# Reordering the vector engine's per-slot work: the softmax reciprocal, its widening, the output read and the LayerNorm apply are spread between the eight masked-max instructions

A Trainium2 kernel in raw Bass, reviewed for correctness before it was run.

## The reference

~~~python
import numpy as np
import jax
import jax.numpy as jnp
def _softmax(x, axis=-1):
    return jax.nn.softmax(x, axis=axis)
def _gelu(x):
    return jax.nn.gelu(x, approximate=True)
def _silu(x):
    return jax.nn.silu(x)
def _sigmoid(x):
    return jax.nn.sigmoid(x)
def _layernorm(x, axis=-1, eps=1e-05):
    m = jnp.mean(x, axis=axis, keepdims=True)
    v = jnp.var(x, axis=axis, keepdims=True)
    return (x - m) / jnp.sqrt(v + eps)
def _scatter_add(tgt, idx, src, axis=0):
    return tgt.at[idx].add(src)
def _segment_sum(src, seg, n):
    return jax.ops.segment_sum(src, seg, n)
kernel_name = 'mk_adj_preln_d2_adj_r2_e9e8a5'
def setup_inputs(seed: int=0):
    np.random.seed(seed)
    _w = jnp.asarray
    def _rec_inputs():
        import jax
        import jax.numpy as jnp
        _gk = jax.random.key(seed)
        x = 7.34e-05 + 1 * jax.random.normal(jax.random.fold_in(_gk, 1), (64, 128, 256), jnp.float32)
        _a = jax.random.bernoulli(jax.random.fold_in(_gk, 2), 0.0625, (128, 128))
        _a = jnp.logical_or(_a, jnp.swapaxes(_a, -1, -2))
        _a = jnp.logical_or(_a, jnp.eye(128, dtype=bool))
        _af = _a.astype(jnp.float32)
        adj = _af
        return (x, adj)
    x, adj = _rec_inputs()
    def _L0_gnn_setup():
        import jax, jax.numpy as jnp
        import numpy as np
        B, N, D, H = (16, 1025, 256, 8)
        LN_EPS = 1e-05
        def _make_mask(key, n):
            n_proto = n - 1
            adj = jax.random.bernoulli(key, 0.03, (n_proto, n_proto)).astype(jnp.float32)
            adj = jnp.clip(adj + adj.T + jnp.eye(n_proto, dtype=jnp.float32), 0.0, 1.0)
            mask = jnp.zeros((n, n), dtype=jnp.float32)
            mask = mask.at[0, :].set(1.0).at[:, 0].set(1.0)
            mask = mask.at[1:, 1:].set(adj)
            return mask
        key = jax.random.key(seed)
        ks = jax.random.split(key, 7)
        s = 1.0 / np.sqrt(D)
        return {'x': jax.random.normal(ks[0], (B, N, D), dtype=jnp.float32), 'w_qkv': jax.random.uniform(ks[1], (D, 3 * D), dtype=jnp.float32, minval=-s, maxval=s), 'w_proj': jax.random.uniform(ks[2], (D, D), dtype=jnp.float32, minval=-s, maxval=s), 'b_proj': jnp.zeros((D,), dtype=jnp.float32), 'ln_gamma': jnp.ones((D,), dtype=jnp.float32), 'ln_beta': jnp.zeros((D,), dtype=jnp.float32), 'attn_mask': _make_mask(ks[3], N)}
    _L0_gnn_all = _L0_gnn_setup()
    _L0_gnn_in = {k: v for k, v in _L0_gnn_all.items() if k in ('w_qkv', 'w_proj', 'b_proj', 'ln_gamma', 'ln_beta')}
    del _L0_gnn_all
    def _L1_gnn_setup():
        import jax, jax.numpy as jnp
        import numpy as np
        B, N, D, H = (4, 1024, 256, 8)
        HD = D // H
        key = jax.random.key(seed)
        ks = jax.random.split(key, 10)
        x = jax.random.normal(ks[0], (B, N, D), dtype=jnp.float32)
        adj = (jax.random.uniform(ks[1], (N, N)) < 0.1).astype(jnp.float32)
        s = 1.0 / np.sqrt(D)
        Wq = jax.random.normal(ks[2], (D, D), dtype=jnp.float32) * s
        Wk = jax.random.normal(ks[3], (D, D), dtype=jnp.float32) * s
        Wv = jax.random.normal(ks[4], (D, D), dtype=jnp.float32) * s
        Wo = jax.random.normal(ks[5], (D, D), dtype=jnp.float32) * s
        bq = jnp.zeros((D,), jnp.float32)
        bk = jnp.zeros((D,), jnp.float32)
        bv = jnp.zeros((D,), jnp.float32)
        bo = jnp.zeros((D,), jnp.float32)
        return {'x': x, 'adj': adj, 'Wq': Wq, 'bq': bq, 'Wk': Wk, 'bk': bk, 'Wv': Wv, 'bv': bv, 'Wo': Wo, 'bo': bo}
    _L1_gnn_all = _L1_gnn_setup()
    _L1_gnn_in = {k: v for k, v in _L1_gnn_all.items() if k in ('Wq', 'bq', 'Wk', 'bk', 'Wv', 'bv', 'Wo', 'bo')}
    del _L1_gnn_all
    return {'x': x, 'adj': adj, 'L0_gnn_w_qkv': _L0_gnn_in['w_qkv'], 'L0_gnn_w_proj': _L0_gnn_in['w_proj'], 'L0_gnn_b_proj': _L0_gnn_in['b_proj'], 'L0_gnn_ln_gamma': _L0_gnn_in['ln_gamma'], 'L0_gnn_ln_beta': _L0_gnn_in['ln_beta'], 'L1_gnn_Wq': _L1_gnn_in['Wq'], 'L1_gnn_bq': _L1_gnn_in['bq'], 'L1_gnn_Wk': _L1_gnn_in['Wk'], 'L1_gnn_bk': _L1_gnn_in['bk'], 'L1_gnn_Wv': _L1_gnn_in['Wv'], 'L1_gnn_bv': _L1_gnn_in['bv'], 'L1_gnn_Wo': _L1_gnn_in['Wo'], 'L1_gnn_bo': _L1_gnn_in['bo']}
def reference(x, adj, L0_gnn_w_qkv, L0_gnn_w_proj, L0_gnn_b_proj, L0_gnn_ln_gamma, L0_gnn_ln_beta, L1_gnn_Wq, L1_gnn_bq, L1_gnn_Wk, L1_gnn_bk, L1_gnn_Wv, L1_gnn_bv, L1_gnn_Wo, L1_gnn_bo):
    import jax
    import jax.numpy as jnp
    def _L0_gnn_ref(x, w_qkv, w_proj, b_proj, ln_gamma, ln_beta, attn_mask):
        import jax, jax.numpy as jnp
        import numpy as np
        B, N, D, H = (16, 1025, 256, 8)
        LN_EPS = 1e-05
        def _make_mask(key, n):
            n_proto = n - 1
            adj = jax.random.bernoulli(key, 0.03, (n_proto, n_proto)).astype(jnp.float32)
            adj = jnp.clip(adj + adj.T + jnp.eye(n_proto, dtype=jnp.float32), 0.0, 1.0)
            mask = jnp.zeros((n, n), dtype=jnp.float32)
            mask = mask.at[0, :].set(1.0).at[:, 0].set(1.0)
            mask = mask.at[1:, 1:].set(adj)
            return mask
        b, n, d = x.shape
        hd = d // H
        scale = hd ** (-0.5)
        qkv = (x @ w_qkv).reshape(b, n, 3, H, hd).transpose(2, 0, 3, 1, 4)
        q, k, v = (qkv[0], qkv[1], qkv[2])
        attn = jnp.einsum('bhnd,bhmd->bhnm', q, k) * scale
        attn = jnp.where(attn_mask[None, None] == 0, -jnp.inf, attn)
        attn = jax.nn.softmax(attn, axis=-1)
        o = jnp.einsum('bhnm,bhmd->bhnd', attn, v).transpose(0, 2, 1, 3).reshape(b, n, d)
        o = o @ w_proj + b_proj
        mu = jnp.mean(o, axis=-1, keepdims=True)
        var = jnp.mean(jnp.square(o - mu), axis=-1, keepdims=True)
        ln = (o - mu) * jax.lax.rsqrt(var + LN_EPS) * ln_gamma + ln_beta
        return o + ln
    def _L1_gnn_ref(x, adj, Wq, bq, Wk, bk, Wv, bv, Wo, bo):
        import jax, jax.numpy as jnp
        import numpy as np
        B, N, D, H = (4, 1024, 256, 8)
        HD = D // H
        b, n, d = x.shape
        q = (x @ Wq + bq).reshape(b, n, H, HD)
        k = (x @ Wk + bk).reshape(b, n, H, HD)
        v = (x @ Wv + bv).reshape(b, n, H, HD)
        scores = jnp.einsum('bqhd,bkhd->bhqk', q, k) / jnp.sqrt(jnp.float32(HD))
        scores = scores + (1.0 - adj)[None, None, :, :] * -1000000000.0
        attn = jax.nn.softmax(scores, axis=-1)
        out = jnp.einsum('bhqk,bkhd->bqhd', attn, v).reshape(b, n, d)
        return out @ Wo + bo
    h = jnp.maximum(_layernorm(x, axis=-1), 0.0)
    x = x + _L0_gnn_ref(h, L0_gnn_w_qkv, L0_gnn_w_proj, L0_gnn_b_proj, L0_gnn_ln_gamma, L0_gnn_ln_beta, adj)
    h = jnp.maximum(_layernorm(x, axis=-1), 0.0)
    x = x + _L1_gnn_ref(h, adj, L1_gnn_Wq, L1_gnn_bq, L1_gnn_Wk, L1_gnn_bk, L1_gnn_Wv, L1_gnn_bv, L1_gnn_Wo, L1_gnn_bo)
    return x
_drawn_inputs = setup_inputs
def setup_inputs(seed=0):
    import zlib
    import numpy as np
    out = dict(_drawn_inputs(seed))
    spreads = {'L0_gnn_b_proj': (0.0, 0.1),
     'L0_gnn_ln_gamma': (1.0, 0.2),
     'L0_gnn_ln_beta': (0.0, 0.1),
     'L1_gnn_bq': (0.0, 0.8),
     'L1_gnn_bk': (0.0, 0.8),
     'L1_gnn_bv': (0.0, 0.1),
     'L1_gnn_bo': (0.0, 0.1)}
    factors = {'L1_gnn_Wq': 3.035, 'L1_gnn_Wk': 2.884}
    for name, (base, spread) in spreads.items():
        noise = np.random.default_rng([zlib.crc32(name.encode()), seed]).standard_normal(out[name].shape)
        drawn = base * np.exp(spread * noise) if base else spread * noise
        out[name] = jnp.asarray(drawn.astype(out[name].dtype))
    for name, factor in factors.items():
        out[name] = (out[name] * factor).astype(out[name].dtype)
    return out
~~~

## The kernel before

This version passed the check below.

~~~python
import concourse.bass as bass
from concourse import mybir
from contextlib import ExitStack
fp32 = mybir.dt.float32
fp32r = mybir.dt.float32r
ALU = mybir.AluOpType
ACT = mybir.ActivationFunctionType
BATCHES, TOK, D, HEADS = 64, 128, 256, 8
HD = D // HEADS
KC = D // 128
QUADS = 128 // HD
G = 4
GROUPS = BATCHES // G
UNITS = 2 * BATCHES
SLOTS = 8
LN_EPS = 1e-5
SCALE = float(HD) ** -0.5
MASKED_FIRST = 1e30
MASKED_SECOND = 1e9
UNIT_OF_SLOT = [(stream, b) for stream in "AB" for b in range(G)]
PIECES = [[("V", "B", i), ("T", "A", i), ("QK", "B", i)] for i in range(G)] + \
         [[("V", "A", i), ("T", "B", i), ("QK", "A", i)] for i in range(G)]
OUT_AFTER = 5
TAIL_AFTER, COPIES_AFTER = 4, 6
X_MID_SLOTS = (3, 4, 5, 6)
X_BETA_SLOTS = (5, 6, 7, 7)
FIRST_PIECES = [("T", "A", b) for b in range(G)] + [(k, "A", i) for i in range(G) for k in ("QK", "V")]
def wait_apart(engine, semaphore, value, passed):
    engine.wait_ge(semaphore, value)
    engine.sem_inc(passed, 1)
class Pass:
    def __init__(self, g, a=True, b=True, ahead=True, load=True):
        self.g, self.a, self.b, self.ahead, self.load = g, a, b, ahead, load
        self.first, self.last = not b, not a
    def active(self, slot):
        return self.a if UNIT_OF_SLOT[slot][0] == "A" else self.b
    def unit(self, slot):
        before = sum(self.active(s) for s in range(slot))
        if self.first:
            return before
        if self.last:
            return UNITS - G + before
        return self.g * SLOTS - G + before
    def pieces(self, slot):
        out = []
        for kind, stream, i in PIECES[slot]:
            if stream == "A" and self.ahead:
                out.append((kind, stream, i, self.g + 1))
            if stream == "B" and kind == "T" and self.a:
                out.append((kind, stream, i, self.g))
            if stream == "B" and kind != "T" and self.b:
                out.append((kind, stream, i, self.g - 1))
        return out
    def piece(self, slot, kind):
        for its_kind, stream, i, group in self.pieces(slot):
            if its_kind == kind:
                return stream, i, group
    def before(self, slot, back):
        at = slot - back
        if at >= 0:
            if not self.active(at):
                return None
            stream, b = UNIT_OF_SLOT[at]
            return stream, b, (self.g if stream == "A" else self.g - 1), self.unit(at)
        if isinstance(self.g, int) and self.g < 2:
            return None
        return "B", G + at, self.g - 2, self.unit(0) + at
HEAD_ORDER = [q + QUADS * c for q in range(QUADS) for c in range(KC)]
LAST = [("B", b, GROUPS - 1, UNITS - G + b) for b in (G - 2, G - 1)]
def each_slot(engine, slot_of):
    for slot in range(SLOTS):
        slot_of(Pass(0, b=False), slot)
    for slot in range(2):
        slot_of(Pass(1), slot)
    with engine.Fori(1, GROUPS - 2) as g:
        for slot in range(2, SLOTS):
            slot_of(Pass(g), slot)
        for slot in range(2):
            slot_of(Pass(g + 1), slot)
    for slot in range(2, SLOTS):
        slot_of(Pass(GROUPS - 2, load=False), slot)
    for slot in range(SLOTS):
        slot_of(Pass(GROUPS - 1, ahead=False, load=False), slot)
    for slot in range(SLOTS):
        slot_of(Pass(GROUPS, a=False, ahead=False, load=False), slot)
def unit_of_b(b, group):
    return (group + 1) * SLOTS - G + UNIT_OF_SLOT.index(("B", b))
def gnn_stack_kernel(nc, x, adj, w_qkv, w_proj, b_proj, ln_gamma, ln_beta,
                     Wq, bq, Wk, bk, Wv, bv, Wo, bo, out):
    ctx = ExitStack()
    with ctx:
        def sb(name, shape, dt=fp32):
            return ctx.enter_context(nc.sbuf_tensor(name, shape, dt))
        def bank(name):
            return ctx.enter_context(nc.psum_tensor(name, [128, 512], fp32))
        def sem(name):
            return ctx.enter_context(nc.semaphore(name))
        def per_stream(name):
            return {"A": sem(name + "_a"), "B": sem(name + "_b")}
        w_in = {s: sb(f"w_in_{s}", [128, KC, 3 * D]) for s in "AB"}
        w_hi = {s: sb(f"w_hi_{s}", [128, KC, 3 * D], fp32r) for s in "AB"}
        w_lo = {s: sb(f"w_lo_{s}", [128, KC, 3 * D], fp32r) for s in "AB"}
        w_out = {s: sb(f"w_out_{s}", [128, KC, D]) for s in "AB"}
        w_out_hi = {s: sb(f"w_out_hi_{s}", [128, KC, D], fp32r) for s in "AB"}
        w_out_lo = {s: sb(f"w_out_lo_{s}", [128, KC, D], fp32r) for s in "AB"}
        adjacency = sb("adjacency", [TOK, TOK])
        penalty = {s: sb(f"penalty_{s}", [TOK, TOK]) for s in "AB"}
        ident = sb("ident", [128, 128])
        gamma_row = sb("gamma_row", [128, D])
        beta_row = sb("beta_row", [128, D])
        bproj_row = sb("bproj_row", [128, D])
        bo_row = sb("bo_row", [128, D])
        bqk_col = sb("bqk_col", [128, 2 * KC])
        bv_col = sb("bv_col", [128, KC])
        bv_wide = sb("bv_wide", [128, KC, 128])
        eps_col = sb("eps_col", [128, G])
        power_col = sb("power_col", [128, G])
        x_in = sb("x_in", [TOK, G, D])
        x_beta = sb("x_beta", [TOK, G, D])
        normed = {s: sb(f"normed_{s}", [TOK, G, D]) for s in "AB"}
        hT_hi = {s: sb(f"hT_hi_{s}", [128, KC, G * TOK], fp32r) for s in "AB"}
        hT_lo = {s: sb(f"hT_lo_{s}", [128, KC, G * TOK], fp32r) for s in "AB"}
        qkT = {s: sb(f"qkT_{s}", [128, 2 * KC, G * TOK]) for s in "AB"}
        v = {s: sb(f"v_{s}", [TOK, G, D]) for s in "AB"}
        attn_out = sb("attn_out", [TOK, G, D])
        attn_ln = sb("attn_ln", [TOK, G, D])
        x_mid = sb("x_mid", [TOK, G, D])
        x_mid_bias = sb("x_mid_bias", [TOK, G, D])
        y = sb("y", [TOK, G, D])
        moments = {s: sb(f"moments_{s}", [TOK, G, 6]) for s in "ABO"}
        mean_var = {s: sb(f"mean_var_{s}", [TOK, G, 2]) for s in "ABO"}
        var_eps = {s: sb(f"var_eps_{s}", [TOK, G]) for s in "ABO"}
        rstd = {s: sb(f"rstd_{s}", [TOK, G]) for s in "ABO"}
        neg_scores = sb("neg_scores", [TOK, HEADS, TOK])
        neg_max = sb("neg_max", [TOK, HEADS])
        probs = [sb(f"probs{i}", [TOK, HEADS, TOK]) for i in range(2)]
        row_sum = sb("row_sum", [TOK, HEADS])
        recip = sb("recip", [TOK, HEADS])
        recip_wide = sb("recip_wide", [TOK, HEADS, HD])
        probsT = sb("probsT", [TOK, HEADS, TOK])
        recipT = sb("recipT", [128, KC, TOK])
        oT = sb("oT", [128, KC, TOK])
        oT_hi = sb("oT_hi", [128, KC, TOK], fp32r)
        oT_lo = sb("oT_lo", [128, KC, TOK], fp32r)
        head_bank = [bank(f"head_bank{j}") for j in range(QUADS)]
        half_bank = [bank(f"half_bank{j}") for j in range(2)]
        recip_out_bank = bank("recip_out_bank")
        oT_bank = bank("oT_bank")
        scores_ps = [head_bank[h % QUADS][:, (h // QUADS) * TOK:(h // QUADS + 1) * TOK] for h in range(HEADS)]
        rT_ps, out_ps, oT_ps = recip_out_bank[:, 0:256], recip_out_bank[:, 256:512], oT_bank[:, 0:256]
        s_w_in, s_w_out = per_stream("w_in_loaded"), per_stream("w_out_loaded")
        s_rows, s_cols, s_adj = sem("rows_loaded"), sem("cols_loaded"), sem("adj_loaded")
        s_load = [sem(f"x_loaded{b}") for b in range(G)]
        s_store = [sem(f"y_stored{b}") for b in range(G)]
        s_pool_const, s_dve_const, s_bias_mm = sem("pool_consts"), sem("dve_consts"), sem("bias_product")
        s_w_hi, s_w_lo = per_stream("w_hi_blocks"), per_stream("w_lo_blocks")
        s_scores, s_pT, s_rT = sem("scores_done"), sem("probsT_halves_done"), sem("recipT_done")
        s_pv, s_out = sem("pv_done"), sem("out_done")
        s_T, s_V, s_QK = per_stream("hT_done"), per_stream("v_done"), per_stream("qk_done")
        s_T_hi, s_T_sb = per_stream("hT_hi_copied"), per_stream("hT_lo_copied")
        s_V_sb, s_QK_sb = per_stream("v_copied"), per_stream("qk_copied")
        s_pT_sb = [sem("probsT_low_copied"), sem("probsT_high_copied")]
        s_rT_sb, s_oT_sb, s_out_read = sem("recipT_copied"), sem("oT_scaled"), sem("out_read")
        s_oT_hi, s_oT_lo = sem("oT_hi_done"), sem("oT_lo_done")
        s_passed_dve, s_passed_sp = sem("dve_waits_passed"), sem("sp_waits_passed")
        s_negmax, s_exp, s_recip = sem("masked_with_max"), sem("exp_done"), sem("recip_done")
        s_recip_wide = sem("recip_widened")
        s_moments = {s: sem(f"moments_done_{s}") for s in "ABO"}
        s_stats = {s: sem(f"stats_done_{s}") for s in "ABO"}
        s_vareps = {s: sem(f"vareps_done_{s}") for s in "ABO"}
        s_rstd = {s: sem(f"rstd_done_{s}") for s in "ABO"}
        s_norm = {s: sem(f"normed_{s}") for s in "ABO"}
        s_mid_part = sem("x_mid_parts")
        s_mid, s_mid_bias = sem("x_mid_done"), sem("x_mid_bias_done")
        s_xbeta = sem("x_beta_done")
        block = ctx.enter_context(nc.Block())
        DVE_CONSTS = 4
        @block.sync
        def _(sp):
            def load_x(b, group):
                sp.dma_start(x_in[:, b, :], x[group * G + b, :, :]).then_inc(s_load[b], 16)
            def row(target, source):
                sp.dma_start(target[:], source.rearrange("(a n) -> a n", a=1).broadcast_to([128, D])).then_inc(s_rows, 16)
            sp.dma_start(w_in["A"][:], w_qkv.rearrange("(c p) n -> p c n", p=128)).then_inc(s_w_in["A"], 16)
            for b in range(G):
                load_x(b, 0)
            sp.dma_start(adjacency[:], adj).then_inc(s_adj, 16)
            for i, w in enumerate((Wq, Wk, Wv)):
                sp.dma_start(w_in["B"][:, :, i * D:(i + 1) * D],
                             w.rearrange("(c p) n -> p c n", p=128)).then_inc(s_w_in["B"], 16)
            sp.dma_start(w_out["B"][:], Wo.rearrange("(c p) n -> p c n", p=128)).then_inc(s_w_out["B"], 16)
            with nc.allow_non_contiguous_dma(reason="bias columns, 256 floats each"):
                for t, col in ((bqk_col[:, 0:KC], bq), (bqk_col[:, KC:2 * KC], bk), (bv_col[:], bv)):
                    sp.dma_start(t, col.rearrange("(c p) -> p c", p=128)).then_inc(s_cols, 16)
            for t, source in ((bo_row, bo), (beta_row, ln_beta), (gamma_row, ln_gamma), (bproj_row, b_proj)):
                row(t, source)
            sp.dma_start(w_out["A"][:], w_proj.rearrange("(c p) n -> p c n", p=128)).then_inc(s_w_out["A"], 16)
            for b in range(G):
                sp.sem_inc(s_store[b], 16)
            def next_x(b, group):
                wait_apart(sp, s_norm["A"], (group - 1) * G + b + 1, s_passed_sp)
                wait_apart(sp, s_xbeta, (group - 1) * G + b + 1, s_passed_sp)
                load_x(b, group)
            def store(unit):
                if unit is not None and unit[0] == "B":
                    _, b, group, n = unit
                    wait_apart(sp, s_out_read, n + 1, s_passed_sp)
                    sp.dma_start(out[group * G + b, :, :], y[:, b, :]).then_inc(s_store[b], 16)
            def slot_of(p, slot):
                if p.load and slot == SLOTS - 1:
                    for b in range(G):
                        next_x(b, p.g + 2)
                store(p.before(slot, 2))
            for b in range(G):
                next_x(b, 1)
            each_slot(sp, slot_of)
            for unit in LAST:
                store(unit)
            for b in range(G):
                sp.wait_ge(s_store[b], 16 * (GROUPS + 1))
        @block.gpsimd
        def _(pool):
            nc.gpsimd.memset(ident[:], 0.0).then_inc(s_pool_const, 1)
            nc.gpsimd.memset(eps_col[:], LN_EPS).then_inc(s_pool_const, 1)
            nc.gpsimd.memset(power_col[:], -0.5).then_inc(s_pool_const, 1)
            pool.wait_ge(s_pool_const, 3)
            nc.gpsimd.affine_select(out=ident[:], in_=ident[:], compare_op=ALU.not_equal, fill=1.0, base=0,
                                    pattern=[[-1, 128]], channel_multiplier=1).then_inc(s_pool_const, 1)
            def rstd_of(kind, b, group, n=1):
                pool.wait_ge(s_stats[kind], group * G + b + n)
                nc.gpsimd.tensor_tensor(var_eps[kind][:, b:b + n], mean_var[kind][:, b:b + n, 1],
                                        eps_col[:, 0:n], ALU.add).then_inc(s_vareps[kind], n)
                pool.wait_ge(s_vareps[kind], group * G + b + n)
                nc.gpsimd.tensor_tensor(rstd[kind][:, b:b + n], var_eps[kind][:, b:b + n],
                                        power_col[:, 0:n], ALU.pow).then_inc(s_rstd[kind], n)
            def x_beta_of(b, group):
                pool.wait_ge(s_load[b], (group + 1) * 16)
                if not (isinstance(group, int) and group == 0):
                    pool.wait_ge(s_mid, (group - 1) * G + b + 1)
                nc.gpsimd.tensor_tensor(x_beta[:, b, :], x_in[:, b, :], beta_row[:], ALU.add).then_inc(s_xbeta, 1)
            def x_mid_of(b, group):
                done = (group * G + b) * 2
                pool.wait_ge(s_norm["O"], group * G + b + 1)
                nc.gpsimd.tensor_tensor(attn_ln[:, b, :], attn_ln[:, b, :], gamma_row[:],
                                        ALU.mult).then_inc(s_mid_part, 1)
                pool.wait_ge(s_mid_part, done + 1)
                nc.gpsimd.tensor_tensor(attn_out[:, b, :], attn_out[:, b, :], attn_ln[:, b, :],
                                        ALU.add).then_inc(s_mid_part, 1)
                pool.wait_ge(s_mid_part, done + 2)
                pool.wait_ge(s_xbeta, group * G + b + 1)
                nc.gpsimd.tensor_tensor(x_mid[:, b, :], attn_out[:, b, :], x_beta[:, b, :],
                                        ALU.add).then_inc(s_mid, 1)
            def x_mid_bias_of(b, group):
                pool.wait_ge(s_mid, group * G + b + 1)
                if not (isinstance(group, int) and group == 0):
                    pool.wait_ge(s_out_read, unit_of_b(b, group - 1) + 1)
                nc.gpsimd.tensor_tensor(x_mid_bias[:, b, :], x_mid[:, b, :], bo_row[:],
                                        ALU.add).then_inc(s_mid_bias, 1)
            rstd_of("A", 0, 0, n=G)
            pool.wait_ge(s_rows, 16 * 4)
            for b in range(G):
                x_beta_of(b, 0)
            pool.wait_ge(s_cols, 16 * 3)
            nc.gpsimd.tensor_copy(bv_wide[:], bv_col[:].unsqueeze(2).to_broadcast([128, KC, 128])).then_inc(s_pool_const, 1)
            pool.wait_ge(s_dve_const, DVE_CONSTS)
            def slot_of(p, slot):
                if p.a and slot in X_MID_SLOTS:
                    rstd_of("O", X_MID_SLOTS.index(slot), p.g)
                if p.ahead and slot < G:
                    rstd_of("A", slot, p.g + 1)
                if p.a and slot >= G:
                    rstd_of("B", slot - G, p.g)
                if p.a and slot in X_MID_SLOTS:
                    x_mid_of(X_MID_SLOTS.index(slot), p.g)
                for b in range(G):
                    if p.ahead and slot == X_BETA_SLOTS[b]:
                        x_beta_of(b, p.g + 1)
                if slot == 7 and p.a:
                    x_mid_bias_of(0, p.g)
                if slot in (0, 1, 2) and p.b:
                    x_mid_bias_of(slot + 1, p.g - 1)
            each_slot(pool, slot_of)
        @block.tensor
        def _(pe):
            copied = {"T": s_T_sb, "V": s_V_sb, "QK": s_QK_sb}
            def transposed_h(stream, b, group, units):
                pe.wait_ge(s_norm[stream], group * G + b + 1)
                if units is not None:
                    pe.wait_ge(s_negmax, units * HEADS)
                for c in range(KC):
                    mm = nc.tensor.transpose(head_bank[b][:, c * 128:(c + 1) * 128],
                                             normed[stream][:, b, c * 128:(c + 1) * 128], ident[:])
                mm.then_inc(s_T[stream], 1)
            def parts(a_hi, a_lo, b_hi, b_lo):
                return (a_hi, b_hi), (a_hi, b_lo), (a_lo, b_hi)
            def values(stream, b, group, bank):
                pe.wait_ge(s_T_sb[stream], group * G + b + 1)
                for t, (h, w) in enumerate(parts(hT_hi[stream], hT_lo[stream], w_hi[stream], w_lo[stream])):
                    for c in range(KC):
                        mm = nc.tensor.matmul(bank[:, 0:D], h[:, c, b * TOK:(b + 1) * TOK], w[:, c, 2 * D:3 * D],
                                              start=(t == 0 and c == 0), stop=(t == 2 and c == KC - 1))
                mm.then_inc(s_V[stream], 1)
            def queries_keys(stream, m, group, bank):
                pe.wait_ge(s_T_sb[stream], (group + 1) * G)
                for t, (h, w) in enumerate(parts(hT_hi[stream], hT_lo[stream], w_hi[stream], w_lo[stream])):
                    for c in range(KC):
                        mm = nc.tensor.matmul(bank[:], w[:, c, m * 128:(m + 1) * 128], h[:, c, :],
                                              start=(t == 0 and c == 0), stop=(t == 2 and c == KC - 1))
                mm.then_inc(s_QK[stream], 1)
            def bank_copied(kind, p, slot):
                if slot > 0:
                    if p.piece(slot - 1, kind) is not None:
                        stream, i, group = p.piece(slot - 1, kind)
                        pe.wait_ge(copied[kind][stream], group * G + i + 1)
                elif not p.last:
                    pe.wait_ge(copied[kind]["A"], (p.g + 1) * G)
            def slot_pieces(p, slot, done):
                for kind, stream, i, group in p.pieces(slot):
                    if kind == "T":
                        transposed_h(stream, i, group, p.unit(slot) + p.active(slot))
                    if kind == "V":
                        if done is None:
                            bank_copied("V", p, slot)
                        if not (p.first and slot < 2):
                            pe.wait_ge(s_oT_sb, p.unit(slot) if done is None else done[3])
                        values(stream, i, group, oT_bank)
                    if kind == "QK":
                        if done is None:
                            bank_copied("QK", p, slot)
                        else:
                            pe.wait_ge(s_pT_sb[0], done[3] + 1)
                        queries_keys(stream, i, group, half_bank[0])
            def scores(stream, b, group, n, p, slot):
                if b == 0:
                    pe.wait_ge(s_QK_sb[stream], (group + 1) * G)
                if not (p.first and slot == 0):
                    pe.wait_ge(s_negmax, n * HEADS)
                if slot > 0 and p.piece(slot - 1, "T") is not None:
                    its_stream, i, its_group = p.piece(slot - 1, "T")
                    pe.wait_ge(s_T_sb[its_stream], its_group * G + i + 1)
                if slot == 0 and not p.first:
                    pe.wait_ge(s_T_sb["B"], p.g * G)
                tokens = slice(b * TOK, (b + 1) * TOK)
                for h in range(HEADS):
                    c, lanes = h // QUADS, slice(HD * (h % QUADS), HD * (h % QUADS + 1))
                    nc.tensor.matmul(scores_ps[h], qkT[stream][lanes, c, tokens],
                                     qkT[stream][lanes, KC + c, tokens],
                                     start=True, stop=True).then_inc(s_scores, 1)
            def transposed_probs(n, p, slot):
                first = p is not None and p.first and slot == 1
                for half in range(2):
                    pe.wait_ge(s_exp, n * HEADS + 4 * (half + 1))
                    if not first:
                        pe.wait_ge(s_pT_sb[half], n)
                    if p is not None and half == 0:
                        bank_copied("QK", p, slot)
                    for i in range(4):
                        mm = nc.tensor.transpose(half_bank[half][:, i * TOK:(i + 1) * TOK],
                                                 probs[(slot - 1) % 2][:, 4 * half + i, :], ident[:])
                    mm.then_inc(s_pT, 1)
                pe.wait_ge(s_recip_wide, n + 1)
                if first:
                    pe.wait_ge(s_dve_const, DVE_CONSTS)
                else:
                    pe.wait_ge(s_out_read, n)
                for c in range(KC):
                    mm = nc.tensor.transpose(rT_ps[:, c * TOK:(c + 1) * TOK],
                                             recip_wide[:, c * QUADS:(c + 1) * QUADS, :].rearrange("p h d -> p (h d)"),
                                             ident[:])
                mm.then_inc(s_rT, 1)
            def probs_values(stream, b, group, n, p, slot):
                pe.wait_ge(s_V_sb[stream], group * G + b + 1)
                if p is not None and p.piece(slot, "V") is not None:
                    its_stream, i, its_group = p.piece(slot, "V")
                    pe.wait_ge(s_V_sb[its_stream], its_group * G + i + 1)
                for half in range(2):
                    pe.wait_ge(s_pT_sb[half], n + 1)
                    if half == 0 and not (isinstance(n, int) and n == 0):
                        pe.wait_ge(s_oT_sb, n)
                    for i in range(4 * half, 4 * half + 4):
                        h = HEAD_ORDER[i]
                        c, lanes = h // QUADS, slice(HD * (h % QUADS), HD * (h % QUADS + 1))
                        mm = nc.tensor.matmul(oT_ps[lanes, c * TOK:(c + 1) * TOK],
                                              v[stream][:, b, h * HD:(h + 1) * HD],
                                              probsT[:, i, :], start=True, stop=True, skip_group_check=True)
                mm.then_inc(s_pv, 1)
            def output(stream, n):
                pe.wait_ge(s_oT_lo, n + 1)
                for t, (o, w) in enumerate(parts(oT_hi, oT_lo, w_out_hi[stream], w_out_lo[stream])):
                    for c in range(KC):
                        mm = nc.tensor.matmul(out_ps, o[:, c, :], w[:, c, :],
                                              start=(t == 0 and c == 0), stop=(t == 2 and c == KC - 1))
                mm.then_inc(s_out, 1)
            def slot_of(p, slot):
                if p.active(slot):
                    stream, b = UNIT_OF_SLOT[slot]
                    scores(stream, b, p.g if stream == "A" else p.g - 1, p.unit(slot), p, slot)
                second, done = p.before(slot, 2), p.before(slot, 1)
                if second is not None:
                    output(second[0], second[3])
                if done is not None:
                    transposed_probs(done[3], p, slot)
                slot_pieces(p, slot, done)
                if done is not None:
                    probs_values(*done, p, slot)
            pe.wait_ge(s_pool_const, 4)
            for kind, stream, i in FIRST_PIECES:
                if kind == "T":
                    transposed_h(stream, i, 0, None)
                if kind == "QK":
                    pe.wait_ge(s_w_lo["A"], 2)
                    if i >= 2:
                        pe.wait_ge(s_QK_sb["A"], i - 1)
                    queries_keys(stream, i, 0, half_bank[i % 2])
                if kind == "V":
                    pe.wait_ge(s_w_lo["A"], 3)
                    if i > 0:
                        pe.wait_ge(s_V_sb["A"], i)
                    values(stream, i, 0, oT_bank)
            pe.wait_ge(s_pool_const, 5)
            pe.wait_ge(s_w_out["B"], 16)
            for c in range(KC):
                mm = nc.tensor.matmul(out_ps, bv_wide[:, c, :], w_out["B"][:, c, :], start=(c == 0), stop=(c == KC - 1))
            mm.then_inc(s_bias_mm, 1)
            for stream in "AB":
                pe.wait_ge(s_w_lo[stream], 4)
            each_slot(pe, slot_of)
            output(LAST[0][0], LAST[0][3])
            transposed_probs(LAST[1][3], None, SLOTS)
            probs_values(*LAST[1], None, SLOTS)
            output(LAST[1][0], LAST[1][3])
        @block.scalar
        def _(act):
            def copy_piece(kind, stream, i, group, qk_bank=None):
                if kind == "T":
                    act.wait_ge(s_T[stream], group * G + i + 1)
                    nc.scalar.activation(hT_hi[stream][:, :, i * TOK:(i + 1) * TOK],
                                         head_bank[i][:, 0:256].rearrange("p (c t) -> p c t", c=KC),
                                         ACT.Relu).then_inc(s_T_hi[stream], 1)
                if kind == "V":
                    act.wait_ge(s_V[stream], group * G + i + 1)
                    nc.scalar.copy(v[stream][:, i, :], oT_bank[:, 0:D]).then_inc(s_V_sb[stream], 1)
                if kind == "QK":
                    act.wait_ge(s_QK[stream], group * G + i + 1)
                    if stream == "A":
                        nc.scalar.copy(qkT[stream][:, i, :], qk_bank[:]).then_inc(s_QK_sb[stream], 1)
                    else:
                        nc.scalar.activation(qkT[stream][:, i, :], qk_bank[:], ACT.Identity,
                                             bias=bqk_col[:, i:i + 1]).then_inc(s_QK_sb[stream], 1)
            def probsT_low(n):
                act.wait_ge(s_pT, 2 * n + 1)
                nc.scalar.copy(probsT[:, 0:4, :].rearrange("p h t -> p (h t)"), half_bank[0][:]).then_inc(s_pT_sb[0], 1)
            def recipT_of(n):
                act.wait_ge(s_rT, n + 1)
                nc.scalar.copy(recipT[:].rearrange("p c t -> p (c t)"), rT_ps).then_inc(s_rT_sb, 1)
            def exps(n, slot, heads):
                for i in heads:
                    h = HEAD_ORDER[i]
                    act.wait_ge(s_negmax, n * HEADS + i + 1)
                    nc.scalar.activation(probs[slot % 2][:, i, :], neg_scores[:, i, :], ACT.Exp, scale=-1.0,
                                         bias=neg_max[:, h:h + 1], accum_out=row_sum[:, h:h + 1]).then_inc(s_exp, 1)
            def slot_of(p, slot):
                done = p.before(slot, 1)
                if p.active(slot):
                    exps(p.unit(slot), slot, range(TAIL_AFTER))
                if done is not None:
                    probsT_low(done[3])
                if p.active(slot):
                    exps(p.unit(slot), slot, range(TAIL_AFTER, COPIES_AFTER))
                if done is not None:
                    recipT_of(done[3])
                for q in p.pieces(slot):
                    if q[0] != "QK":
                        copy_piece(*q)
                if p.active(slot):
                    exps(p.unit(slot), slot, range(COPIES_AFTER, HEADS))
                for q in p.pieces(slot):
                    if q[0] == "QK":
                        copy_piece(*q, half_bank[0])
            def weights_hi(stream, block):
                if block < 3:
                    cols = slice(block * D, (block + 1) * D)
                    nc.scalar.activation(w_hi[stream][:, :, cols], w_in[stream][:, :, cols], ACT.Copy,
                                         scale=(-SCALE if block == 0 else 1.0)).then_inc(s_w_hi[stream], 1)
                else:
                    nc.scalar.copy(w_out_hi[stream][:], w_out[stream][:]).then_inc(s_w_hi[stream], 1)
            act.wait_ge(s_w_in["A"], 16)
            weights_hi("A", 0)
            weights_hi("A", 1)
            for kind, stream, i in FIRST_PIECES:
                if kind == "V" and i == 0:
                    act.wait_ge(s_w_in["B"], 16 * 3)
                if kind == "V" and i < 3:
                    weights_hi("B", i)
                copy_piece(kind, stream, i, 0, half_bank[i % 2])
                if kind == "T" and i == G - 1:
                    weights_hi("A", 2)
            for stream in "BA":
                act.wait_ge(s_w_out[stream], 16)
                weights_hi(stream, 3)
            each_slot(act, slot_of)
            probsT_low(LAST[1][3])
            recipT_of(LAST[1][3])
        @block.vector
        def _(dve):
            def moments_of(kind, source, b):
                nc.vector.bn_stats(moments[kind][:, b, :], source).then_inc(s_moments[kind], 1)
            def mean_var_of(kind, b, group):
                wait_apart(dve, s_moments[kind], group * G + b + 1, s_passed_dve)
                nc.vector.bn_aggr(mean_var[kind][:, b, :], moments[kind][:, b, :]).then_inc(s_stats[kind], 1)
            def moments_in(b, group):
                dve.wait_ge(s_load[b], (group + 1) * 16)
                moments_of("A", x_in[:, b, :], b)
            def moments_mid(b, group):
                dve.wait_ge(s_mid, group * G + b + 1)
                moments_of("B", x_mid[:, b, :], b)
            def norm(kind, target, source, b, group):
                dve.wait_ge(s_rstd[kind], group * G + b + 1)
                nc.vector.tensor_scalar(target[:, b, :], source[:, b, :], mean_var[kind][:, b, 0:1],
                                        rstd[kind][:, b:b + 1], ALU.subtract, ALU.mult).then_inc(s_norm[kind], 1)
            def recip_of(n):
                dve.wait_ge(s_exp, (n + 1) * HEADS)
                nc.vector.reciprocal(recip[:], row_sum[:]).then_inc(s_recip, 1)
                dve.wait_ge(s_recip, n + 1)
                nc.vector.tensor_copy(recip_wide[:],
                                      recip[:].unsqueeze(2).to_broadcast([TOK, HEADS, HD])).then_inc(s_recip_wide, 1)
            def probsT_high(n):
                dve.wait_ge(s_pT, 2 * n + 2)
                nc.vector.tensor_copy(probsT[:, 4:8, :].rearrange("p h t -> p (h t)"),
                                      half_bank[1][:]).then_inc(s_pT_sb[1], 1)
            def mask_max(stream, n, heads):
                for i in heads:
                    h = HEAD_ORDER[i]
                    if h < QUADS:
                        wait_apart(dve, s_scores, n * HEADS + QUADS + h + 1, s_passed_dve)
                    nc.vector.tensor_tensor_reduce(out=neg_scores[:, i, :], in0=scores_ps[h], in1=penalty[stream][:],
                                                   scale=1.0, scalar=3e38, op0=ALU.add, op1=ALU.min,
                                                   accum_out=neg_max[:, h:h + 1]).then_inc(s_negmax, 1)
            def scale_oT(n):
                dve.wait_ge(s_pv, n + 1)
                dve.wait_ge(s_rT_sb, n + 1)
                nc.vector.tensor_tensor(oT[:].rearrange("p c t -> p (c t)"), oT_ps,
                                        recipT[:].rearrange("p c t -> p (c t)"), ALU.mult).then_inc(s_oT_sb, 1)
            def round_oT(n):
                dve.wait_ge(s_oT_sb, n + 1)
                nc.vector.tensor_copy(oT_hi[:], oT[:]).then_inc(s_oT_hi, 1)
            def oT_rest(n):
                dve.wait_ge(s_oT_hi, n + 1)
                nc.vector.tensor_tensor(oT_lo[:], oT[:], oT_hi[:].bitcast(fp32), ALU.subtract).then_inc(s_oT_lo, 1)
            def hT_rest(stream, b, group):
                dve.wait_ge(s_T_hi[stream], group * G + b + 1)
                tokens = slice(b * TOK, (b + 1) * TOK)
                nc.vector.scalar_tensor_tensor(
                    out=hT_lo[stream][:, :, tokens], in0=head_bank[b][:, 0:256].rearrange("p (c t) -> p c t", c=KC),
                    scalar=0.0, in1=hT_hi[stream][:, :, tokens].bitcast(fp32),
                    op0=ALU.max, op1=ALU.subtract).then_inc(s_T_sb[stream], 1)
            def read_output(done):
                stream, b, group, n = done
                dve.wait_ge(s_out, n + 1)
                if stream == "A":
                    nc.vector.tensor_tensor(attn_out[:, b, :], out_ps, bproj_row[:], ALU.add).then_inc(s_out_read, 1)
                else:
                    dve.wait_ge(s_mid_bias, group * G + b + 1)
                    dve.wait_ge(s_store[b], 16 * (group + 1))
                    nc.vector.tensor_tensor(y[:, b, :], out_ps, x_mid_bias[:, b, :], ALU.add).then_inc(s_out_read, 1)
            def slot_of(p, slot):
                second, done, n = p.before(slot, 2), p.before(slot, 1), p.unit(slot)
                norm_a, norm_b = p.ahead and slot < G, p.a and slot >= G
                if second is not None:
                    scale_oT(second[3])
                if norm_a:
                    moments_in(slot, p.g + 1)
                if norm_b:
                    moments_mid(slot - G, p.g)
                if second is not None:
                    round_oT(second[3])
                if norm_a:
                    mean_var_of("A", slot, p.g + 1)
                if norm_b:
                    mean_var_of("B", slot - G, p.g)
                if second is not None:
                    oT_rest(second[3])
                if p.a and slot in X_MID_SLOTS:
                    norm("O", attn_ln, attn_out, X_MID_SLOTS.index(slot), p.g)
                if done is not None:
                    recip_of(done[3])
                if p.active(slot):
                    mask_max(UNIT_OF_SLOT[slot][0], n, range(OUT_AFTER))
                if second is not None:
                    read_output(second)
                if p.active(slot):
                    mask_max(UNIT_OF_SLOT[slot][0], n, range(OUT_AFTER, HEADS))
                if norm_a:
                    norm("A", normed["A"], x_in, slot, p.g + 1)
                if norm_b:
                    norm("B", normed["B"], x_mid, slot - G, p.g)
                if done is not None:
                    probsT_high(done[3])
                if second is not None and second[0] == "A":
                    dve.wait_ge(s_out_read, second[3] + 1)
                    moments_of("O", attn_out[:, second[1], :], second[1])
                for q in p.pieces(slot):
                    if q[0] == "T":
                        hT_rest(*q[1:])
                if second is not None and second[0] == "A":
                    mean_var_of("O", second[1], p.g)
            def weights_lo(stream, block):
                dve.wait_ge(s_w_hi[stream], block + 1)
                if block < 3:
                    cols = slice(block * D, (block + 1) * D)
                    nc.vector.scalar_tensor_tensor(out=w_lo[stream][:, :, cols], in0=w_in[stream][:, :, cols],
                                                   scalar=(-SCALE if block == 0 else 1.0),
                                                   in1=w_hi[stream][:, :, cols].bitcast(fp32),
                                                   op0=ALU.mult, op1=ALU.subtract).then_inc(s_w_lo[stream], 1)
                else:
                    nc.vector.tensor_tensor(w_out_lo[stream][:], w_out[stream][:], w_out_hi[stream][:].bitcast(fp32),
                                            ALU.subtract).then_inc(s_w_lo[stream], 1)
            for b in range(G):
                moments_in(b, 0)
            for b in range(G):
                mean_var_of("A", b, 0)
            for b in range(G):
                norm("A", normed["A"], x_in, b, 0)
            weights_lo("A", 0)
            weights_lo("A", 1)
            for kind, stream, i in FIRST_PIECES:
                if kind == "T":
                    hT_rest(stream, i, 0)
                    if i == G - 1:
                        weights_lo("A", 2)
                if kind == "V" and i < 3:
                    weights_lo("B", i)
            dve.wait_ge(s_adj, 16)
            dve.wait_ge(s_cols, 16 * 3)
            nc.vector.tensor_scalar(penalty["A"][:], adjacency[:], 0.0, MASKED_FIRST,
                                    ALU.is_equal, ALU.mult).then_inc(s_dve_const, 1)
            nc.vector.tensor_scalar(penalty["B"][:], adjacency[:], 1.0, -MASKED_SECOND,
                                    ALU.subtract, ALU.mult).then_inc(s_dve_const, 1)
            nc.vector.tensor_scalar(bqk_col[:, 0:KC], bqk_col[:, 0:KC], -SCALE, None, ALU.mult).then_inc(s_dve_const, 1)
            for stream in "BA":
                weights_lo(stream, 3)
            dve.wait_ge(s_rows, 16 * 4)
            dve.wait_ge(s_bias_mm, 1)
            nc.vector.tensor_tensor(bo_row[:], out_ps, bo_row[:], ALU.add).then_inc(s_dve_const, 1)
            dve.wait_ge(s_dve_const, DVE_CONSTS)
            each_slot(dve, slot_of)
            for last in LAST:
                scale_oT(last[3])
                round_oT(last[3])
                oT_rest(last[3])
                if last is LAST[0]:
                    recip_of(LAST[1][3])
                    read_output(last)
                    probsT_high(LAST[1][3])
            read_output(LAST[1])
_INS = ["x", "adj", "L0_gnn_w_qkv", "L0_gnn_w_proj", "L0_gnn_b_proj", "L0_gnn_ln_gamma", "L0_gnn_ln_beta",
        "L1_gnn_Wq", "L1_gnn_bq", "L1_gnn_Wk", "L1_gnn_bk", "L1_gnn_Wv", "L1_gnn_bv", "L1_gnn_Wo", "L1_gnn_bo"]
def kernel(**inputs):
    import numpy as np
    import concourse.bacc as bacc
    from concourse.bass_utils import run_bass_kernel_spmd
    nc = bacc.Bacc("TRN2", target_bir_lowering=False, num_devices=1)
    arrays, args = {}, []
    for name in _INS:
        a = np.ascontiguousarray(inputs[name])
        arrays[f"in_{name}"] = a
        args.append(nc.dram_tensor(f"in_{name}", a.shape, mybir.dt.from_np(a.dtype), kind="ExternalInput").ap())
    args.append(nc.dram_tensor("out_x", (BATCHES, TOK, D), fp32, kind="ExternalOutput").ap())
    gnn_stack_kernel(nc, *args)
    return run_bass_kernel_spmd(nc, [arrays], core_ids=[0]).results[0]["out_x"]
~~~

## The change

The vector engine should start the masked maxima of a new unit as soon as its scores arrive, instead of first waiting for the previous unit's last exponentials. The reciprocal of the previous unit's row sums moves behind the second head and its widening behind the third. The output read follows the fourth head, and the inner LayerNorm's normalisation follows the fifth. This gives the scalar engine its first maxima earlier and fills the vector engine's waits with useful work.

~~~diff
--- before.py
+++ after.py
@@ -19,9 +19,9 @@
 MASKED_SECOND = 1e9
 UNIT_OF_SLOT = [(stream, b) for stream in "AB" for b in range(G)]
 PIECES = [[("V", "B", i), ("T", "A", i), ("QK", "B", i)] for i in range(G)] + \
          [[("V", "A", i), ("T", "B", i), ("QK", "A", i)] for i in range(G)]
-OUT_AFTER = 5
+OUT_AFTER = 4
 TAIL_AFTER, COPIES_AFTER = 4, 6
 X_MID_SLOTS = (3, 4, 5, 6)
 X_BETA_SLOTS = (5, 6, 7, 7)
 FIRST_PIECES = [("T", "A", b) for b in range(G)] + [(k, "A", i) for i in range(G) for k in ("QK", "V")]
@@ -520,23 +520,23 @@
                                         rstd[kind][:, b:b + 1], ALU.subtract, ALU.mult).then_inc(s_norm[kind], 1)
             def recip_of(n):
                 dve.wait_ge(s_exp, (n + 1) * HEADS)
                 nc.vector.reciprocal(recip[:], row_sum[:]).then_inc(s_recip, 1)
+            def widen_recip(n):
                 dve.wait_ge(s_recip, n + 1)
                 nc.vector.tensor_copy(recip_wide[:],
                                       recip[:].unsqueeze(2).to_broadcast([TOK, HEADS, HD])).then_inc(s_recip_wide, 1)
             def probsT_high(n):
                 dve.wait_ge(s_pT, 2 * n + 2)
                 nc.vector.tensor_copy(probsT[:, 4:8, :].rearrange("p h t -> p (h t)"),
                                       half_bank[1][:]).then_inc(s_pT_sb[1], 1)
-            def mask_max(stream, n, heads):
-                for i in heads:
-                    h = HEAD_ORDER[i]
-                    if h < QUADS:
-                        wait_apart(dve, s_scores, n * HEADS + QUADS + h + 1, s_passed_dve)
-                    nc.vector.tensor_tensor_reduce(out=neg_scores[:, i, :], in0=scores_ps[h], in1=penalty[stream][:],
-                                                   scale=1.0, scalar=3e38, op0=ALU.add, op1=ALU.min,
-                                                   accum_out=neg_max[:, h:h + 1]).then_inc(s_negmax, 1)
+            def mask_max(stream, n, i):
+                h = HEAD_ORDER[i]
+                if h < QUADS:
+                    wait_apart(dve, s_scores, n * HEADS + QUADS + h + 1, s_passed_dve)
+                nc.vector.tensor_tensor_reduce(out=neg_scores[:, i, :], in0=scores_ps[h], in1=penalty[stream][:],
+                                               scale=1.0, scalar=3e38, op0=ALU.add, op1=ALU.min,
+                                               accum_out=neg_max[:, h:h + 1]).then_inc(s_negmax, 1)
             def scale_oT(n):
                 dve.wait_ge(s_pv, n + 1)
                 dve.wait_ge(s_rT_sb, n + 1)
                 nc.vector.tensor_tensor(oT[:].rearrange("p c t -> p (c t)"), oT_ps,
@@ -579,18 +579,19 @@
                 if norm_b:
                     mean_var_of("B", slot - G, p.g)
                 if second is not None:
                     oT_rest(second[3])
-                if p.a and slot in X_MID_SLOTS:
-                    norm("O", attn_ln, attn_out, X_MID_SLOTS.index(slot), p.g)
-                if done is not None:
-                    recip_of(done[3])
-                if p.active(slot):
-                    mask_max(UNIT_OF_SLOT[slot][0], n, range(OUT_AFTER))
-                if second is not None:
-                    read_output(second)
-                if p.active(slot):
-                    mask_max(UNIT_OF_SLOT[slot][0], n, range(OUT_AFTER, HEADS))
+                for head in range(HEADS):
+                    if p.active(slot):
+                        mask_max(UNIT_OF_SLOT[slot][0], n, head)
+                    if head == 1 and done is not None:
+                        recip_of(done[3])
+                    if head == 2 and done is not None:
+                        widen_recip(done[3])
+                    if head == OUT_AFTER - 1 and second is not None:
+                        read_output(second)
+                    if head == OUT_AFTER and p.a and slot in X_MID_SLOTS:
+                        norm("O", attn_ln, attn_out, X_MID_SLOTS.index(slot), p.g)
                 if norm_a:
                     norm("A", normed["A"], x_in, slot, p.g + 1)
                 if norm_b:
                     norm("B", normed["B"], x_mid, slot - G, p.g)
@@ -649,8 +650,9 @@
                 round_oT(last[3])
                 oT_rest(last[3])
                 if last is LAST[0]:
                     recip_of(LAST[1][3])
+                    widen_recip(LAST[1][3])
                     read_output(last)
                     probsT_high(LAST[1][3])
             read_output(LAST[1])
 _INS = ["x", "adj", "L0_gnn_w_qkv", "L0_gnn_w_proj", "L0_gnn_b_proj", "L0_gnn_ln_gamma", "L0_gnn_ln_beta",
~~~

## The check

The check is the build for the chip, then a run in the instruction-level simulator with its race detector on. The run must end, and the outputs must be finite and agree with the reference within bounds. The ways it can end:

A. it passes
B. a data race: two accesses to the same memory (SBUF, PSUM or DRAM) that nothing orders, a PSUM bank conflict among them
C. a semaphore race: a wait that different increments can meet, or an increment or clear that is not ordered with a wait and can change what the wait sees
D. deadlock or hang: instructions wait on each other for ever, whether the build finds the cycle, the simulator stops, or the run times out
E. NaN or inf turns up in an output or on the way
F. wrong values: finite, but they differ from the reference by more than the check allows
G. a read of memory that was never written or still holds another tile's data, or an access out of bounds
H. the build refuses the kernel: no space, an operand or instruction that the hardware rules do not allow, or a check of the builder such as low-precision accumulation
I. the chip stops the program with an error

## The review, before the run

Let n be the unit of a slot. The vector engine's order was: norm O, reciprocal(n-1), widen(n-1), maxima 0..4, output read, maxima 5..7. It is now: maxima 0 and 1, reciprocal(n-1), max 2, widen(n-1), max 3, output read, max 4, norm O, maxima 5..7. The old `recip_of` stood before every maximum, so it also ordered buffers it does not name. Each of these needs a new proof.

**`neg_scores` and `neg_max`, overwritten by the vector engine while the scalar engine may read unit n-1.** The old guard was `dve.wait_ge(s_exp, (n + 1) * HEADS)`. Maxima 0 and 1 now precede it.
- In steady state `scale_oT(n-2)` waits for `s_rT_sb`. `recipT_of` follows exps 0..5 of unit n-1 in scalar program order.
- In slot 1 of the first pass there is no `second`. There `hT_rest` of slot 0 waits for `s_T_hi`, whose copy also follows exps 0..5 of unit 0.
- Maxima 2..7 still follow the `s_exp` wait. This pair is safe.

**`row_sum`, written by the scalar engine and read by the vector engine.** There is one copy, `row_sum = sb("row_sum", [TOK, HEADS])`. `exps` writes it through `accum_out=row_sum[:, h:h + 1]`, and `nc.vector.reciprocal(recip[:], row_sum[:])` reads all eight columns.
- The read-after-write side holds: reciprocal(n-1) waits for `s_exp` at 8n.
- The write-after-read side needs exp(n, 0) to follow reciprocal(n-1). The only gate on exp(n, i) is `act.wait_ge(s_negmax, n * HEADS + i + 1)`.
- Before the change, every one of unit n's `s_negmax` increments came after the reciprocal. Now 8n+1 and 8n+2 are posted before it.

Take n = 1, slot 1 of `Pass(0, b=False)`. Max 0 raises `s_negmax` to 9 and exp(1, 0) may start, writing `row_sum[:, 0]`. Max 1 raises it to 10 and exp(1, 1) may write `row_sum[:, 4]`, since `HEAD_ORDER` begins 0, 4. Only then does the vector engine wait for `s_exp` at 8 and read columns 0..7 for unit 0. That wait is already satisfied when exp(1, 0) runs, so it holds nothing back.

The scalar engine's other waits before exp(1, 0) do not help. They are the waits before slot 0, the slot 0 piece copy and the unit 0 maxima, and none depends on this reciprocal. In later slots the earlier scalar waits concern `probsT`, `recipT` and pieces of older work. The engines are independent instruction streams ordered only by semaphores (the Trainium skill, "Trainium Architecture — The Big Picture"), so these accesses are unordered. If the write wins, unit n-1 is divided by unit n's sums for heads 0 and 4. Exp(n, 2) onwards is safe, because max 2 follows the reciprocal.

**`recip`, `recip_wide`.** `widen_recip` keeps its wait on `s_recip`. The tensor engine's earlier read of `recip_wide` is covered by `scale_oT`'s `s_pv` wait. Safe.

**`probs` and `probsT`.** `probs` alternates on `slot % 2`. Exp(n) reuses the buffer of unit n-2, whose transposes precede `s_pv` and therefore max 0. Safe.

**PSUM.** Score banks are still read after `s_scores` at 8n+4+h+1. Moving the output read one head earlier keeps its `s_out` wait, and the tensor engine still waits for `s_out_read`. Safe.

**`attn_out`, `attn_ln`.** Norm O touches index slot-3 while the A output read touches slot-2. The gpsimd engine's `x_mid_of` still waits for `s_norm["O"]`. Safe.

**Counts and deadlock.** Each unit still makes one reciprocal, one widening, eight maxima and one output read. Inactive slots still run the head loop, and the tail calls `widen_recip`. The scores do not depend on reciprocal(n-1), so no cycle appears. The semaphores stay monotone with one producer each.

**Shapes and numerics.** Operands, dtypes and formulas are unchanged.

Least trust: `row_sum` between `recip_of(done)` and exps 0 and 1 of the next unit.

A 6%, B 86%, C 2%, D 1%, E 0.5%, F 3%, G 0.5%, H 0.5%, I 0.5%.

Forecast: B

## The result

The version failed with a data race.

~~~text
RaceCondition: Single-core race (core 0)
WRITE(row_sum) without proper synchronization with prior op READ(row_sum) which is DVE instruction #55, but this WRITE is only synchronized with DVE instructions through #52.
Prior Instruction I-4191 : DVE Reciprocal wait:S[exp_done]>=8 out=[dt.float32@recip_set:[[8, 128], [1, 8]]] in=[dt.float32@row_sum_set:[[8, 128], [1, 8]]]  update:S[recip_done]++1
Current Instruction I-3061 : ACT Activation wait:S[masked_with_max]>=9 out=[dt.float32@probs1_set:[[1024, 128], [1, 128]], dt.float32@row_sum_set:[[8, 128], [1, 1]]] in=[dt.float32@neg_scores_set:[[1024, 128], [1, 128]], dt.float32@neg_max_set:[[8, 128], [1, 1]], -1, 0] func=ActivationFunctionType.Exp  update:S[exp_done]++1
~~~

## The repair

A later version passed the same check. Against the failing version:

~~~diff
--- before.py
+++ after.py
@@ -131,10 +131,10 @@
         mean_var = {s: sb(f"mean_var_{s}", [TOK, G, 2]) for s in "ABO"}
         var_eps = {s: sb(f"var_eps_{s}", [TOK, G]) for s in "ABO"}
         rstd = {s: sb(f"rstd_{s}", [TOK, G]) for s in "ABO"}
-        neg_scores = sb("neg_scores", [TOK, HEADS, TOK])
-        neg_max = sb("neg_max", [TOK, HEADS])
+        neg_scores = [sb(f"neg_scores{i}", [TOK, HEADS, TOK]) for i in range(2)]
+        neg_max = [sb(f"neg_max{i}", [TOK, HEADS]) for i in range(2)]
         probs = [sb(f"probs{i}", [TOK, HEADS, TOK]) for i in range(2)]
-        row_sum = sb("row_sum", [TOK, HEADS])
+        row_sum = [sb(f"row_sum{i}", [TOK, HEADS]) for i in range(2)]
         recip = sb("recip", [TOK, HEADS])
         recip_wide = sb("recip_wide", [TOK, HEADS, HD])
         probsT = sb("probsT", [TOK, HEADS, TOK])
@@ -457,8 +457,9 @@
                 for i in heads:
                     h = HEAD_ORDER[i]
                     act.wait_ge(s_negmax, n * HEADS + i + 1)
-                    nc.scalar.activation(probs[slot % 2][:, i, :], neg_scores[:, i, :], ACT.Exp, scale=-1.0,
-                                         bias=neg_max[:, h:h + 1], accum_out=row_sum[:, h:h + 1]).then_inc(s_exp, 1)
+                    nc.scalar.activation(probs[slot % 2][:, i, :], neg_scores[slot % 2][:, i, :], ACT.Exp, scale=-1.0,
+                                         bias=neg_max[slot % 2][:, h:h + 1],
+                                         accum_out=row_sum[slot % 2][:, h:h + 1]).then_inc(s_exp, 1)
             def slot_of(p, slot):
                 done = p.before(slot, 1)
                 if p.active(slot):
@@ -518,9 +519,9 @@
                 dve.wait_ge(s_rstd[kind], group * G + b + 1)
                 nc.vector.tensor_scalar(target[:, b, :], source[:, b, :], mean_var[kind][:, b, 0:1],
                                         rstd[kind][:, b:b + 1], ALU.subtract, ALU.mult).then_inc(s_norm[kind], 1)
-            def recip_of(n):
+            def recip_of(n, slot):
                 dve.wait_ge(s_exp, (n + 1) * HEADS)
-                nc.vector.reciprocal(recip[:], row_sum[:]).then_inc(s_recip, 1)
+                nc.vector.reciprocal(recip[:], row_sum[slot % 2][:]).then_inc(s_recip, 1)
             def widen_recip(n):
                 dve.wait_ge(s_recip, n + 1)
                 nc.vector.tensor_copy(recip_wide[:],
@@ -529,13 +530,13 @@
                 dve.wait_ge(s_pT, 2 * n + 2)
                 nc.vector.tensor_copy(probsT[:, 4:8, :].rearrange("p h t -> p (h t)"),
                                       half_bank[1][:]).then_inc(s_pT_sb[1], 1)
-            def mask_max(stream, n, i):
+            def mask_max(stream, n, slot, i):
                 h = HEAD_ORDER[i]
                 if h < QUADS:
                     wait_apart(dve, s_scores, n * HEADS + QUADS + h + 1, s_passed_dve)
-                nc.vector.tensor_tensor_reduce(out=neg_scores[:, i, :], in0=scores_ps[h], in1=penalty[stream][:],
+                nc.vector.tensor_tensor_reduce(out=neg_scores[slot % 2][:, i, :], in0=scores_ps[h], in1=penalty[stream][:],
                                                scale=1.0, scalar=3e38, op0=ALU.add, op1=ALU.min,
-                                               accum_out=neg_max[:, h:h + 1]).then_inc(s_negmax, 1)
+                                               accum_out=neg_max[slot % 2][:, h:h + 1]).then_inc(s_negmax, 1)
             def scale_oT(n):
                 dve.wait_ge(s_pv, n + 1)
                 dve.wait_ge(s_rT_sb, n + 1)
@@ -582,9 +583,9 @@
                     oT_rest(second[3])
                 for head in range(HEADS):
                     if p.active(slot):
-                        mask_max(UNIT_OF_SLOT[slot][0], n, head)
+                        mask_max(UNIT_OF_SLOT[slot][0], n, slot, head)
                     if head == 1 and done is not None:
-                        recip_of(done[3])
+                        recip_of(done[3], slot - 1)
                     if head == 2 and done is not None:
                         widen_recip(done[3])
                     if head == OUT_AFTER - 1 and second is not None:
@@ -650,7 +651,7 @@
                 round_oT(last[3])
                 oT_rest(last[3])
                 if last is LAST[0]:
-                    recip_of(LAST[1][3])
+                    recip_of(LAST[1][3], SLOTS - 1)
                     widen_recip(LAST[1][3])
                     read_output(last)
                     probsT_high(LAST[1][3])
~~~

## Which parts matter

Each of these was run through the same check:

- only the part of the repair at lines 460 to 461 (from `nc.scalar.activation(probs[slot % 2][:, i, :], neg_scores[:, i, :], AC`) of the failing version: was refused by the build ("IndexError: too many indices for AP: access pattern is 2-dimensional, but 3 were indexed /   line 502, in _: each_slot(act, slot_of) /   line 72, in each_slot: slot_of(Pass(0, b=False), slot)")
- the repair without its part at lines 134 to 137 (from `neg_scores = sb("neg_scores", [TOK, HEADS, TOK])`) of the failing version: was refused by the build ("IndexError: too many indices for AP: access pattern is 2-dimensional, but 3 were indexed /   line 502, in _: each_slot(act, slot_of) /   line 72, in each_slot: slot_of(Pass(0, b=False), slot)")

## Why

**The fault.** `row_sum = sb("row_sum", [TOK, HEADS])` is one buffer shared by successive units. The scalar engine writes it through `accum_out=row_sum[:, h:h + 1]`. The vector engine reads all eight columns in `nc.vector.reciprocal(recip[:], row_sum[:])`. The write for unit n has one relevant gate, `act.wait_ge(s_negmax, n * HEADS + i + 1)`.

Before the change, `recip_of` stood ahead of every maximum of unit n. Any `s_negmax` increment for unit n therefore proved that the reciprocal of unit n-1 had read `row_sum`. The new loop calls `recip_of` only under `if head == 1 and done is not None`, after maxima 0 and 1, so the first two increments no longer prove it.

**The message.** It concerns units 0 and 1 in slot 1 of `Pass(0, b=False)`.
- Unit 0 posts 8 `s_negmax` increments. Max 0 of unit 1 posts the ninth, which releases `wait:S[masked_with_max]>=9`.
- That activation writes `probs1` (1 % 2 = 1) and one column of `row_sum`.
- The reciprocal of unit 0 carries `wait:S[exp_done]>=8` and comes after max 0 and max 1 on the vector engine.
- The write is therefore ordered only with vector instructions "through #52", and the reciprocal is "#55".

The reciprocal's own wait does not hold the write back. The eighth `s_exp` increment comes from unit 0's last exponential, which precedes unit 1's first in scalar order. By the code, exp(n, 1) on column 4 is equally exposed; the message names one pair.

**The repair.** `row_sum` becomes two buffers, chosen by `slot % 2` in `exps` and passed as `slot - 1` to `recip_of`. The reciprocal of unit n-1 and the exponentials of unit n now use different buffers. The older buffer is next written by unit n+1, whose first maximum follows that reciprocal in vector order. At the wrap from slot 7 to slot 0, `slot - 1` is -1, and -1 % 2 is 1, the parity of slot 7. The `row_sum` lines thus cure the reported race and keep the new order.

The `neg_scores` and `neg_max` lines have nothing to do with this message, but by the code they are needed. In slot 5 of `Pass(GROUPS, a=False, ...)`, `p.before(5, 2)` is slot 3, which is inactive, so no `scale_oT` runs. Slot 4 of that pass has no pieces, so no `hT_rest` runs either. Maxima 0 and 1 of unit 125 wait only for scores, and those scores wait for `s_negmax` at 1000. Nothing makes them wait for exponentials 0 and 1 of unit 124, which read the same parts of `neg_scores` and `neg_max`. The old first-place `recip_of`, with its wait for `s_exp` at 1000, did that.

With two copies, the next overwrite comes in slot 6, after slot 5's reciprocal. A repair of `row_sum` alone should therefore still race at the end of the kernel (not run).

**What is not settled.** Both partial runs stopped with an `IndexError`, because declarations and indexing must change together. They do not separate `row_sum` from the other two buffers. No comparison of the failing version's output with the reference is shown.

## On a chip

It could do harm on a chip: if the exponential's sum lands before the reciprocal reads, heads 0 or 4 of the previous unit are divided by the wrong sum, and nothing in the code would report it. This rests on the code and on the Trainium skill, "Trainium Architecture — The Big Picture", which states that the engines run independently and meet only through semaphores. No chip run is shown, and how often the write would win is not known.

## The review in hindsight

The review was right in letter, buffer and place. The deciding step was to ask which increments the old place of `recip_of` had kept behind its read of `row_sum`: "Before the change, every one of unit n's `s_negmax` increments came after the reciprocal. Now 8n+1 and 8n+2 are posted before it." Its example, unit 1 released at `s_negmax` 9, is the pair that the tool reported.

There is one real flaw. On `neg_scores` and `neg_max` it treated the steady state and "slot 1 of the first pass", then concluded "This pair is safe." It did not check every active slot where `second` is `None`. Slot 1 of `Pass(1)` is another, and `hT_rest` of slot 0 covers it. Slot 5 of `Pass(GROUPS, a=False, ahead=False, load=False)` is a third, and there both `scale_oT` and the pieces of slot 4 are missing. Evaluating `before(5, 2)` and `pieces(4)` for that pass would have shown a second unordered pair. No run above isolates it.

## What to carry to other kernels

When a wait or an instruction is moved later in one engine's stream, list every buffer that its old place protected, including those it does not name. For each semaphore increment that now comes before it, ask which other engine that increment releases and what that engine then overwrites. If that overwrite can hit a buffer whose read has moved behind the signal, check that the overwriting engine is held by some other wait (a wait on the reader's side does not hold it), or give the buffer a second copy and check that copy's reuse in the same way. Repeat the proof for the first and last passes, where the work that supplied the ordering may be switched off.
